# A change to a kernel

A Trainium2 kernel in raw Bass. Each change is traced through the code before it is run; then its result is given, and at the end why.

## The inputs

The reference program's inputs, by name, type and shape:

~~~text
x: float32 [1250, 1024]
src: int32 [20000]
dst: int32 [20000]
edge_type_8: int32 [20000]
L0_gnn_weight: float32 [8, 1024, 1024]
L0_gnn_root: float32 [1024, 1024]
L0_gnn_bias: float32 [1024]
L0_gnn_w_gate: float32 [2048, 1024]
L0_gnn_b_gate: float32 [1024]
L1_gnn_W: float32 [1024, 1024]
L1_gnn_b: float32 [1024]
~~~

## The kernel

This version passes the check below. Parts that the changes do not touch are left out, as marked.

~~~python
import concourse.bass as bass
from concourse import mybir
from contextlib import ExitStack
F32 = mybir.dt.float32
F32R = mybir.dt.float32r
F16 = mybir.dt.float16
BF16 = mybir.dt.bfloat16
I32 = mybir.dt.int32
I16 = mybir.dt.int16
ALU = mybir.AluOpType
ACT = mybir.ActivationFunctionType
AXIS_X = mybir.AxisListType.X
P = 128
N, D, R, E = 1250, 1024, 8, 20000
NT = (N + P - 1) // P
NPAD = NT * P
LAST = N - (NT - 1) * P
KT = D // P
HW = 512
EPART, ECOL = 125, E // 125
EROWS = ECOL // 2
NPAIR = (E // 2 + N // 2 + NT * (P - 1)) // P
ETILES = 2 * NPAIR
NKEY = NT * R
# ... lines 25 to 27 left out
UNITS_Y = 2 * R
TILES_BODY = 2 * NT
SUBSTEPS = 2 * TILES_BODY
YROWS = R * NPAD
NCOL = NPAD // 2
# ... lines 33 to 40 left out
PLACE_TILE = 19
PLACE_TILES = 5
# ... lines 43 to 49 left out
TURN0_STEP, TURN1_STEP = 412, 416
SUMS0_STEP, SUMS1_STEP = 219, 321
LEAD = 2
STEPS_GEMM = SUBSTEPS * (UNITS_Y + 4) // 2
STEPS_ALL = STEPS_GEMM + 2 * NT
def spread(start, end):
    steps = end - start
# ... lines 57 to 65 left out
        self.eng, self.sem, self.at = eng, sem, 0
    def link(self, ins):
        ins.then_inc(self.sem, 1)
        self.at = self.at + 1
        self.eng.wait_ge(self.sem, self.at)
# ... lines 71 to 77 stand in the diff
    hhi_d = dram("h_hi", (KT * P, D))
    hlo_d = dram("h_lo", (KT * P, D))
    rec_d = dram("records", (P * ETILES, 4), I32)
    edge_d = dram("edge_rows", (2, E), F16)
    ctx = ExitStack()
    with ctx:
# ... lines 84 to 86 left out
        for name, size in (("xt_hi", KT * NPAD * 4), ("xt_lo", KT * NPAD * 4), ("w_hi", 32 * KB), ("w_lo", 32 * KB),
# ... lines 88 to 91 left out
        def place(name, shape, dt, where, skip=0):
            return nc.alloc_sbuf_tensor_at(name, shape, dt, offset=at[where] + skip)
# ... lines 94 to 101 left out
        XHI = place("XHI", [P, KT * NPAD], F32R, "xt_hi")
        XLO = place("XLO", [P, KT * NPAD], F32R, "xt_lo")
        WHI = place("WHI", [P, 2 * KT * HW], F32R, "w_hi")
        WLO = place("WLO", [P, 2 * KT * HW], F32R, "w_lo")
        WORK = place("WORK", [P, 7 * D], F32, "work")
        SPHI = place("SPHI", [P, 2 * D], F32R, "split_hi")
        SPLO = place("SPLO", [P, 2 * D], F32R, "split_lo")
        STAGE = place("STAGE", [P, 2, HW], F32, "stage")
        ONEHOT = place("ONEHOT", [P, SLOTS, P], F32R, "onehot")
        xhi = XHI[:, :].rearrange("p (k n) -> p k n", k=KT)
        xlo = XLO[:, :].rearrange("p (k n) -> p k n", k=KT)
        rows_hi, rows_lo = (place(name, [P, KT * NPAD], F32, at_name)[:, :].rearrange("p (k n) -> p k n", k=KT)
                            for name, at_name in (("ROWS_HI", "xt_hi"), ("ROWS_LO", "xt_lo")))
        GCN = 2 * KT * HW
        gcn_hi = XHI[:, 0:GCN].rearrange("p (k n) -> p k n", k=KT)
        gcn_lo = XLO[:, 0:GCN].rearrange("p (k n) -> p k n", k=KT)
# ... lines 118 to 124 stand in the diff
        whi = WHI[:, :].rearrange("p (b k n) -> p b k n", b=2, k=KT)
        wlo = WLO[:, :].rearrange("p (b k n) -> p b k n", b=2, k=KT)
        hhi = WHI[:, :].rearrange("p (s n) -> p s n", s=KT)
# ... lines 128 to 130 left out
        HST_HI = place("HST_HI", [P, D], F32R, "stage")
        HST_LO = place("HST_LO", [P, D], F32R, "xt_hi", (UT + D) * 4)
        CIN = [place("CIN0", [P, NPAD], I16, "raw_w"), place("CIN1", [P, NPAD], I16, "stage")]
        U = WORK[:, 0:NT * HW].rearrange("p (g n) -> p g n", g=NT)
        COUNT = WORK[:, 0:NT * NPAD // 2].bitcast(I16).rearrange("p (g n) -> p g n", g=NT)
# ... lines 136 to 138 left out
        XIN = WORK[:, 5 * D:7 * D].rearrange("p (r n) -> p r n", r=2)
        ROOT = WORK[:, 6 * D:7 * D]
        USUM = place("USUM", [P, D], F32, "raw_w")[:, :]
# ... lines 142 to 145 left out
        GATE = [place("GATE", [P, D], F32, "split_hi", 4 * D)[:, :], WORK[:, 0:D]]
# ... lines 147 to 151 left out
        KEYHOT = place("KEYHOT", [P, 2, CHUNK, NKEY], F16, "split_hi")
# ... lines 153 to 156 left out
        DSTHOT = place("DSTHOT", [P, 4, NCOL], BF16, "split_hi")
        SRCHOT = place("SRCHOT", [P, 4, P], BF16, "split_hi", 4 * NCOL * 2)
        TALLY = place("TALLY", [P, 2, NCOL], I32, "split_lo")
        WORTH = place("WORTH", [P, ETILES], F32, "raw_w")
# ... lines 161 to 210 left out
        IDENT = small("IDENT", [P, P], F32)
        GROUP = small("GROUP", [1, NPAIR], I32)
        DINV = small("DINV", [P, NT], F32)
        SRC_LOC = place("SRC_LOC", [P, ETILES], F32, "early")
        CELL = place("CELL", [P, ETILES], F32, "early", 4 * ETILES)
        ADDR = place("ADDR", [EPART, ECOL], I32, "early", 8 * ETILES)
        COLS = place("COLS", [P, NCOL], F16, "early", 8 * ETILES + 4 * ECOL)
# ... lines 218 to 223 left out
        STATS = small("STATS", [P, 2, 6], F32)
# ... lines 225 to 230 left out
        PG = ctx.enter_context(nc.psum_tensor("PG", [P, 4, HW], F32))
        PM = ctx.enter_context(nc.psum_tensor("PM", [P, 4, HW], F32))
        def sem(name):
            return ctx.enter_context(nc.semaphore(name))
# ... lines 235 to 239 left out
        w_hi = sem("w_hi")
        w_split = sem("w_split")
        gemm_done = sem("gemm_done")
        evac_done = sem("evac_done")
        y_out = [sem(f"y_out{b}") for b in range(2)]
# ... lines 245 to 285 left out
        pair_done = sem("pair_done")
        pair_added = sem("pair_added")
        agg_out = sem("agg_out")
        u0_in = [sem(f"u0_in{b}") for b in range(4)]
        u0_summed = sem("u0_summed")
# ... lines 291 to 301 stand in the diff
        u_in = sem("u_in")
        gate_in = [sem(f"gate_in{b}") for b in range(2)]
        rows_in = sem("rows_in")
        gcn_in = [sem(f"gcn_in{c}") for c in range(4)]
# ... lines 306 to 343 left out
                return TANH_SECOND
            return TANH_ODD if t % 2 else TANH_MAIN
# ... lines 346 to 358 stand in the diff
            return 2 if t == 1 else 0
        def h_bank(t):
            return 0 if t == NT - 2 else 2
        def counts_of(d, b):
            if d == 0:
                return SPHI[:, 0:NPAD], SPLO[:, 0:NPAD]
            return XHI[:, b * NPAD:(b + 1) * NPAD], XLO[:, b * NPAD:(b + 1) * NPAD]
        def after(eng, s, value):
            if not (isinstance(value, int) and value <= 0):
                eng.wait_ge(s, value)
        @block.sync
        def _(sp):
            def load_slice(b, k, weight, h):
                sp.dma_start(wraw[:, b, k, :], weight[k * P:(k + 1) * P, h * HW:(h + 1) * HW]).then_inc(w_in[b][k], 16)
            def load_unit(n, b, weight, h):
                for k in range(KT):
                    sp.wait_ge(gemm_done, (n - 1) * NT + max(0, k - 1))
                    load_slice(b, k, weight, h)
            def load_x(t):
                if t >= 2:
                    sp.wait_ge(x_turned, 2 * (t - 1))
                rows = min(P, N - t * P)
                sp.dma_start(XIN[0:rows, t % 2, :], x[t * P:t * P + rows, :]).then_inc(x_in[t % 2], 16)
# ... lines 382 to 393 left out
            for h in range(2):
                for i in range(1 - h, R // 2):
                    for b in range(2):
                        weight = w_rel[bass.ds(2 * i + b, 1), :, :].rearrange("a p n -> (a p) n")
                        load_unit(2 * i + (b + h * R), b, weight, h)
            for n, (weight, h) in enumerate([(w_root, 0), (w_root, 1), (w_gate[D:2 * D], 0), (w_gate[D:2 * D], 1)]):
                load_unit(UNITS_Y + n, n % 2, weight, h)
# ... lines 401 to 407 stand in the diff
                after(sp, u_ready, t)
# ... lines 409 to 454 stand in the diff
                    sp.wait_ge(msg_split, 2 * NPAIR - 1)
                    sp.dma_start(USUM[:, 0:HW], agg_d[0:P, :]).then_inc(sums0_in, 16)
# ... lines 457 to 464 stand in the diff
            load_gate(1)
            load_u(3)
# ... lines 467 to 472 left out
            def load_c(d, b):
                after(sp, c_split, d - 1)
                sp.dma_start(CIN[b][:, :], count_d[:, bass.ds(d * NPAD, NPAD)]).then_inc(c_in[b], 16)
            def load_res(d, b):
                after(sp, out_ready, d - 1)
                sp.dma_start(res[b], x1_d[bass.ds(d * P, P), :]).then_inc(res_in[b], 16)
# ... lines 479 to 484 stand in the diff
                sp.dma_start(hlo[:, s, :].bitcast(F32), hlo_d[s * P:(s + 1) * P, :]).then_inc(h_in[s], 16)
            load_c(1, 1)
# ... lines 487 to 497 left out
        def _(pool):
# ... lines 499 to 553 left out
            pool.wait_ge(cells_added, NPAIR + AHEAD)
# ... lines 555 to 559 left out
            for run in range(2):
                for b in range(2):
                    pool.wait_ge(y_out[b], 16 * R * NT // 2 * (run + 1))
                pool.wait_ge(rows_free, run + 1)
                for tile in range(ETILES):
                    pair = tile // 2 + run * NPAIR
                    after(pool, msg_split if tile % 2 else pair_summed, pair - (SLOTS - 1))
                    pool.sem_inc(passed_pool, 1)
                    pool.indirect_dma_start(
                        out=raw[tile % (2 * SLOTS)], out_offset=None, in_=y_d[0:(run + 1) * YROWS, :],
                        in_offset=bass.IndirectOffsetOnAxis(ap=REC[:, tile, 0:1], axis=0),
                        bounds_check=(run + 1) * YROWS - 1, oob_is_err=False).then_inc(got[tile % (2 * SLOTS)], 16)
                if run == 0:
                    pool.wait_ge(pair_added, NPAIR)
# ... lines 574 to 587 stand in the diff
                nc.gpsimd.tensor_tensor(gcn_lo[:, k, cols], gcn_raw[:, k, cols], gcn_hi[:, k, cols].bitcast(F32),
                                        ALU.subtract).then_inc(gcn_split, 1)
            def rstd(t):
                pool.wait_ge(var_ready, t + 1)
                nc.gpsimd.tensor_tensor(RSTD[:, :], VAR[:, :], MINUS_HALF[:, 0:1], ALU.pow).then_inc(rstd_ready, 1)
            for k in range(KT // 2):
                gcn_low(0, k)
            rstd(0)
            for k in range(KT // 2, KT):
# ... lines 597 to 603 stand in the diff
        @block.tensor
        def _(pe):
            def turn_x(t):
# ... lines 607 to 609 left out
                for half in range(2):
                    g = 2 * t + half
                    bank = g % 4 if t < 4 else g % 2
                    after(pe, x_split, g - 3 if t < 5 else g - 1)
                    for j in range(4):
                        k = 4 * half + j
                        last = pe.transpose(PM[:, bank, j * P:(j + 1) * P], XIN[:, t % 2, k * P:(k + 1) * P], IDENT[:, :])
                    last.then_inc(x_turned, 1)
            def gemm(i, jt, b, first_unit=False):
                j, t = jt // NT, jt % NT
                q = i * TILES_BODY + jt
                bank = jt % 4
# ... lines 622 to 627 left out
                for k in range(4 * b, 4 * b + 4):
                    if first_unit and t == 0:
                        pe.wait_ge(w_split, k + 1)
                    for n, (lhs, rhs) in enumerate(((xhi, whi), (xhi, wlo), (xlo, whi))):
                        last = pe.matmul(PG[:, bank, :], lhs[:, k, t * P:(t + 1) * P], rhs[:, j % 2, k, :],
                                         start=(k == 0 and n == 0), stop=(k == KT - 1 and n == 2))
                if b == 1:
                    last.then_inc(gemm_done, 1)
            def count_pair(pair, n):
# ... lines 637 to 639 left out
                for e in range(2):
                    for h in range(2):
                        last = pe.matmul(PM[:, 2 * (n % 2) + h, 0:NCOL // 2], SRCHOT[:, (2 * n + e) % 4, :],
# ... lines 643 to 652 left out
            def turn_edges():
                pe.wait_ge(edge_cast, 1)
                pe.wait_ge(x_split, 2 * 4)
                for a in range(3):
                    for h in range(2):
                        last = pe.transpose(PM[0:EPART, 2, (2 * a + h) * EROWS:(2 * a + h + 1) * EROWS],
                                            EDGE_F[:, a, h * EPART:(h + 1) * EPART], IDENT[0:EROWS, 0:EROWS])
                last.then_inc(edge_turned, 1)
            def histogram(c):
                pe.wait_ge(chunk_ready, c + 1)
                after(pe, hist_taken, c)
                for e in range(CHUNK):
                    hot = LOCHOT[0:EPART, c % 2, e, :]
                    pe.matmul(PM[:, 2, e * NT:(e + 1) * NT], hot, GRPHOT[0:EPART, c % 2, e, :], start=True, stop=True)
                    last = pe.matmul(PM[:, 3, 0:NKEY], hot, KEYHOT[0:EPART, c % 2, e, :],
                                     start=(c == 0 and e == 0), stop=(c == CHUNKS - 1 and e == CHUNK - 1))
                last.then_inc(chunk_done, 1)
# ... lines 670 to 674 left out
            def look_up(c):
                pe.wait_ge(lanes_ready, c + 1)
                for e in range(CHUNK):
# ... lines 678 to 680 left out
                    for part in range(2):
                        last = pe.matmul(PM[:, 1 + e // 6, e % 6 * NKEY:(e % 6 + 1) * NKEY], hot, COUNT_16[:, part, :],
                                         start=(part == 0), stop=(part == 1))
                last.then_inc(looked_up, 1)
            def sort_matmuls(q):
# ... lines 686 to 691 left out
                c, part = divmod(q - PLACE_TILE, PLACE_TILES)
                if 0 <= c < CHUNKS and part == 1:
                    look_up(c)
            def turn_u0(t):
                pe.wait_ge(u0_summed, t + 1)
# ... lines 697 to 707 stand in the diff
                    pe.wait_ge(u0_split, t + 1)
# ... lines 709 to 720 stand in the diff
                        turn_u0(0)
                    gemm(s // SUBSTEPS, s % SUBSTEPS // 2, s % 2)
                    return
                t, h = divmod(s - STEPS_GEMM, 2)
# ... lines 725 to 727 left out
            def steps(start, end, pairs={}, pair_step=None):
                for s in range(start, end):
                    half_tile(s)
                    for pair in pairs.get(s, ()):
                        pair_step(pair, pair)
# ... lines 733 to 748 left out
            pe.wait_ge(cells_taken, NPAIR + AHEAD)
            pe.transpose(PM[:, 3, 0:P], DEG_MAX[:, 0:1].to_broadcast([P, P]), IDENT[:, :]).then_inc(deg_max_turned, 1)
            steps(RUN0_FROM, RUN1_FROM, RUN0_PAIRS, lambda pair, n: message_pair(pair, n % SLOTS, 0))
            steps(RUN1_FROM, TURN0_STEP, RUN1_PAIRS, lambda pair, n: message_pair(pair, n % SLOTS, 1))
            def turn_u(t):
                pe.wait_ge(u_ready, t + 1)
                after(pe, u_split, t)
                for k in range(KT // 2):
                    last = pe.transpose(PM[:, 0, k * P:(k + 1) * P], USUM[:, HW + k * P:HW + (k + 1) * P], IDENT[:, :])
                last.then_inc(u_turned, 1)
            def gate(t, h):
                bank = z_bank(t) + h
                pe.wait_ge(u_split, t + 1)
                if t < 2:
# ... lines 763 to 769 stand in the diff
                    s = h * (KT // 2) + k
                    if t == 0:
                        pe.wait_ge(w_split, (UNITS_Y + 5) * KT + s + 1)
                    for n, (lhs, rhs) in enumerate(((high, whi), (high, wlo), (low, whi))):
                        last = pe.matmul(PG[:, bank, :], lhs[:, k * P:(k + 1) * P], rhs[:, 1, s, :],
                                         start=(k == 0 and n == 0), stop=(k == KT // 2 - 1 and n == 2))
                if h == 1:
                    last.then_inc(z_done, 1)
            def turn_x1(t):
                pe.wait_ge(x1_ready, t + 1)
                after(pe, x1_split, t)
                for k in range(KT):
                    last = pe.transpose(PM[:, 2 + k // 4, (k % 4) * P:(k % 4 + 1) * P], X1[t % 2][:, k * P:(k + 1) * P], IDENT[:, :])
                last.then_inc(x1_turned, 1)
            def conv_in(t, h):
# ... lines 785 to 793 left out
                for k in range(KT):
                    if t == 0:
                        pe.wait_ge(gcn_split, h * KT + k + 1)
                    for n, (lhs, rhs) in enumerate(((high, gcn_hi), (high, gcn_lo), (low, gcn_hi))):
                        last = pe.matmul(PG[:, h_bank(t) + h, :], lhs[:, k * P:(k + 1) * P], rhs[:, k, h * HW:(h + 1) * HW],
                                         start=(k == 0 and n == 0), stop=(k == KT - 1 and n == 2))
                if h == 1:
                    last.then_inc(h_done, 1)
# ... lines 802 to 839 left out
            def conv(d, b, first):
# ... lines 841 to 844 left out
                for s in order:
# ... lines 846 to 856 left out
                    for n, part in enumerate(h_parts(s)):
                        for h in range(2):
                            last = pe.matmul(PG[:, 2 * b + h, :], c_hi[:, s * P:(s + 1) * P],
# ... lines 860 to 862 left out
            def conv_by_halves(d, b):
# ... lines 864 to 866 left out
                for h in range(2):
                    for s in range(KT + 2):
                        for n, part in enumerate(h_parts(s)):
                            last = pe.matmul(PG[:, 2 * b + h, :], c_hi[:, s * P:(s + 1) * P], part[:, h * HW:(h + 1) * HW],
# ... lines 871 to 886 left out
        def _(act):
            def x_high(t):
                for half in range(2):
                    g = 2 * t + half
                    act.wait_ge(x_turned, g + 1)
                    bank = g % 4 if t < 4 else g % 2
# ... lines 893 to 922 left out
            def scale_row(pair, slot, run):
                act.wait_ge(got[2 * slot], 16 * (run * NPAIR // SLOTS + pair // SLOTS + 1))
                nc.scalar.activation(raw[2 * slot], raw[2 * slot], ACT.Copy,
                                     scale=REC[:, 2 * pair, 1:2].bitcast(F32)).then_inc(row_scaled, 1)
            def msg_high(pair, slot, run):
                act.wait_ge(pair_summed, run * NPAIR + pair + 1)
                after(act, pair_done, run * NPAIR + pair + 1 - SLOTS)
                nc.scalar.activation(sp_hi[:, slot, :], raw[2 * slot + 1], ACT.Copy).then_inc(msg_hi, 1)
            def message(pair, run):
                if pair == 0:
                    scale_row(0, 0, run)
                if pair + 1 < NPAIR:
                    scale_row(pair + 1, (pair + 1) % SLOTS, run)
                msg_high(pair, pair % SLOTS, run)
            def take_counts(pair, n):
                act.wait_ge(cells_done, pair + (1 + AHEAD))
                act.wait_ge(cells_added, pair + (AHEAD - 1))
                nc.scalar.activation(TALLY[:, n % 2, :].rearrange("p (h n) -> p h n", h=2),
# ... lines 941 to 952 stand in the diff
                    evac(i, jt)
                if STEPS_GEMM - 2 <= s < STEPS_ALL - 2:
                    u0_high((s - STEPS_GEMM + 2) // 2)
# ... lines 956 to 967 stand in the diff
                                act.wait_ge(src_fields, 2)
                                src_hot(0)
                                src_hot(1)
                            take_counts(pair, pair)
                            if pair + 2 < NPAIR:
                                src_hot(pair + 2)
                        else:
                            message(pair, run)
# ... lines 976 to 992 left out
            def gcn_high(h):
                cols = slice(h * HW, (h + 1) * HW)
                for k in range(KT):
                    act.wait_ge(gcn_in[2 * h + k // (KT // 2)], 16)
                    nc.scalar.activation(gcn_hi[:, k, cols], gcn_raw[:, k, cols], ACT.Copy).then_inc(gcn_high_done, 1)
            def u_high(t):
# ... lines 999 to 1001 left out
                nc.scalar.activation(u_parts(t)[0], PM[:, 0, :], ACT.Copy).then_inc(u_hi, 1)
# ... lines 1003 to 1007 left out
            def h_high(t, d0, d1):
                act.wait_ge(h_done, t + 1)
                act.wait_ge(dinv_ready, 1)
                for half, d_ap in ((0, d0), (1, d1)):
                    nc.scalar.activation(d_ap, PG[:, h_bank(t) + half, :], ACT.Copy, scale=DINV[:, bass.ds(t, 1)]).then_inc(h_hi, 1)
            def x1_high(t):
# ... lines 1014 to 1020 left out
                for half in range(2):
                    nc.scalar.activation(x1_parts(t)[0][:, half * HW:(half + 1) * HW], PM[:, 2 + half, :], ACT.Copy).then_inc(x1_hi, 1)
                act.dma_start(x1_d[bass.ds(t * P, P), :], X1[t % 2]).then_inc(x1_out[t % 2], 16)
            def h_store(t):
                act.wait_ge(h_split, t + 1)
                act.dma_start(hhi_d[bass.ds(t * P, P), :], HST_HI[:, :].bitcast(F32)).then_inc(h_out, 16)
                act.dma_start(hlo_d[bass.ds(t * P, P), :], HST_LO[:, :].bitcast(F32)).then_inc(h_out, 16)
            def staged_h(t):
                if t == 0:
                    act.wait_ge(mixed, 2)
                after(act, h_out, t * 32)
                h_high(t, HST_HI[:, 0:HW], HST_HI[:, HW:D])
            u_high(0)
# ... lines 1034 to 1047 stand in the diff
            x1_high(0)
            gcn_high(1)
            for i in range(NT - 3):
# ... lines 1051 to 1066 left out
            def store(d, b, rows):
                act.wait_ge(out_ready, d + 1)
                if rows == P:
                    act.dma_start(out[bass.ds(d * P, P), :], result[b]).then_inc(out_done[b], 16)
                else:
                    act.dma_start(out[d * P:N, :], result[b][0:rows, :]).then_inc(out_done[b], 16)
# ... lines 1073 to 1080 left out
        def _(dve):
# ... lines 1082 to 1084 left out
            def x_low(t):
                for half in range(2):
# ... lines 1087 to 1090 left out
                    bank = g % 4 if t < 4 else g % 2
# ... lines 1092 to 1222 left out
            def sort_step(q):
# ... lines 1224 to 1244 left out
                elif q >= PLACE_TILE:
                    c, part = divmod(q - PLACE_TILE, PLACE_TILES)
# ... lines 1247 to 1258 left out
            def count_setup():
# ... lines 1260 to 1277 left out
                for g in range(NT):
                    last = V.tensor_copy(COUNT[:, g, g * P:(g + 1) * P], IDENT[:, :])
                link(last)
            def count_hot(pair, n):
                dve.wait_ge(cells_done, pair + (AHEAD - 1))
                for e in range(2):
                    s = (2 * n + e) % 4
                    tile = bass.ds(pair * 2 + e, 1)
                    last = V.tensor_scalar(DSTHOT[:, s, :], COLS[:, :], CELL[:, tile], WORTH[:, tile], ALU.is_equal, ALU.mult)
# ... lines 1287 to 1289 left out
            def count_add(pair, n):
# ... lines 1291 to 1293 left out
                V.tensor_tensor(acc, acc, TALLY[:, n % 2, :].bitcast(I16), ALU.add).then_inc(cells_added, 1)
                dve.wait_ge(cells_added, pair + 1 + AHEAD)
            def msg_sum(pair, slot, run):
                dve.wait_ge(got[2 * slot + 1], 16 * (run * NPAIR // SLOTS + pair // SLOTS + 1))
                dve.wait_ge(row_scaled, run * NPAIR + pair + 1)
                V.scalar_tensor_tensor(raw[2 * slot + 1], raw[2 * slot + 1], REC[:, 2 * pair + 1, 1:2].bitcast(F32),
                                       raw[2 * slot], ALU.mult, ALU.add).then_inc(pair_summed, 1)
                V.tensor_scalar(ONEHOT[:, slot, :], IOTA[:, 0:P], REC[:, 2 * pair, 2:3].bitcast(F32), None,
                                ALU.is_equal).then_inc(pair_ready, 1)
            def msg_low(pair, slot, run):
                dve.wait_ge(msg_hi, run * NPAIR + pair + 1)
                V.tensor_tensor(sp_lo[:, slot, :], raw[2 * slot + 1], sp_hi[:, slot, :].bitcast(F32),
                                ALU.subtract).then_inc(msg_split, 1)
            def msg_add(pair, n, run):
                g = group_of(pair)
                dve.wait_ge(pair_done, pair + (run * NPAIR + 1))
                acc = U[:, bass.ds(g, 1), :].rearrange("p a n -> p (a n)")
                V.tensor_tensor(acc, acc, PM[:, n % SLOTS, :], ALU.add).then_inc(pair_added, 1)
                dve.wait_ge(pair_added, pair + (run * NPAIR + 1))
            def count_step(pair):
# ... lines 1314 to 1316 left out
                if pair == NPAIR - 1:
# ... lines 1318 to 1322 left out
                msg_low(pair, pair % SLOTS, run)
            def last_adds(run):
                for pair in range(NPAIR - (SLOTS - 1), NPAIR):
# ... lines 1326 to 1353 stand in the diff
                        pair_step(pair)
                    if s % 2 == 0 and s % SUBSTEPS > 0:
                        w_low_next(s // SUBSTEPS, s % SUBSTEPS // 2 - 1)
                    if s >= STEPS_GEMM - 12:
                        upper_gate_work(s)
                    for pair in messages.get(s, ()):
                        message_step(pair, run)
# ... lines 1361 to 1381 left out
            for row in raw[:4]:
                last = V.memset(row, 0.0)
            last.then_inc(rows_free, 1)
# ... lines 1385 to 1394 left out
            V.tensor_scalar(REC[:, :, 0], REC[:, :, 0], float(YROWS), None, ALU.add).then_inc(rows_free, 1)
# ... lines 1396 to 1399 left out
            def make_u(t):
# ... lines 1401 to 1406 left out
                V.tensor_tensor(USUM[:, HW:D], U[:, t, :], ROOT[:, HW:D], ALU.add).then_inc(u_ready, 1)
            def u_low(t):
                high, low = u_parts(t)
                dve.wait_ge(u_hi, t + 1)
                V.tensor_tensor(low, PM[:, 0, :], high.bitcast(F32), ALU.subtract).then_inc(u_split, 1)
            def norm(y, ready, t):
                for h in range(2):
                    last = V.bn_stats(STATS[:, h, :], y[:, h * HW:(h + 1) * HW])
                link(last)
                norm_from_stats(y, ready, t)
            def norm_from_stats(y, ready, t):
                dve.sem_inc(passed_dve, 1)
                link(V.bn_aggr(MV[:, :], STATS[:, :, :].rearrange("p a b -> p (a b)")))
                V.tensor_scalar(VAR[:, :], MV[:, 1:2], EPS, None, ALU.add).then_inc(var_ready, 1)
                dve.wait_ge(rstd_ready, t + 1)
# ... lines 1422 to 1433 stand in the diff
            def less_rows(t):
                tanh = tanh_of(t)
                dve.wait_ge(tanh_done, t + 1)
                dve.wait_ge(rows_in, t * 16 + 16)
                link(V.tensor_tensor(tanh, tanh, XROWS, ALU.subtract))
            def blend(t):
                y, gate = X1[t % 2], GATE[t % 2]
                dve.wait_ge(z_read, t + 1)
                after(dve, x1_turned, t - 1)
                after(dve, x1_out[t % 2], t // 2 * 16)
                link(V.tensor_tensor(gate, gate, tanh_of(t), ALU.mult))
# ... lines 1445 to 1447 left out
            def h_low(t, high, low):
# ... lines 1449 to 1451 left out
                V.scalar_tensor_tensor(low[:, HW:D], PG[:, h_bank(t) + 1, :], sc, high[:, HW:D].bitcast(F32), ALU.mult,
                                       ALU.subtract).then_inc(h_split, 1)
            def x1_low(t):
# ... lines 1455 to 1457 left out
                V.tensor_tensor(low[:, HW:D], PM[:, 3, :], high[:, HW:D].bitcast(F32), ALU.subtract).then_inc(x1_split, 1)
# ... lines 1459 to 1462 left out
            steps(TURN0_STEP + 1, TURN1_STEP + 1)
            u_low(1)
            steps(TURN1_STEP + 1, STEPS_ALL + 2)
            make_u(2)
            gate_bias(0)
# ... lines 1468 to 1470 left out
            blend(0)
            gate_bias(1)
            make_z(1)
# ... lines 1474 to 1480 stand in the diff
                    u_low(3)
                else:
# ... lines 1483 to 1488 left out
                if i + 4 < NT:
                    x1_low(i + 1)
# ... lines 1491 to 1497 stand in the diff
            blend(NT - 1)
            h_low(NT - 3, HST_HI[:, :], HST_LO[:, :])
            x1_low(NT - 1)
            def counts_high(d, b):
# ... lines 1502 to 1505 left out
                after(dve, conv_done, d - 1)
                V.tensor_copy(counts_of(d, b)[0], CIN[b][:, :]).then_inc(c_high, 1)
            def counts_low(d, b):
                dve.wait_ge(c_high, d + 1)
                high, low = counts_of(d, b)
                V.tensor_tensor(low, CIN[b][:, :], high.bitcast(F32), ALU.subtract).then_inc(c_split, 1)
# ... lines 1512 to 1514 left out
            def finish(d, b):
# ... lines 1516 to 1521 left out
                for h in range(2):
                    last = V.scalar_tensor_tensor(y[:, h * HW:(h + 1) * HW], PG[:, 2 * b + h, :], DINV[:, bass.ds(d, 1)],
                                                  BIAS_GCN[:, h * HW:(h + 1) * HW], ALU.mult, ALU.add)
                last.then_inc(conv_read, 1)
# ... lines 1526 to 1529 left out
            def finish_halves(d, b):
# ... lines 1531 to 1533 left out
                for h in range(2):
# ... lines 1535 to 1539 left out
                    last = V.bn_stats(STATS[:, h, :], half)
# ... lines 1541 to 1578 left out
~~~

## The check

Each version is built for the chip and then run in the instruction-level simulator with its race detector on. The run must end, and the outputs must be finite and agree with the reference within bounds. A version can fail by a data race, a semaphore race, a deadlock, NaN or inf, wrong values, a read of memory that it has not written, or a refusal by the build. The simulator fills memory that was never written with NaN and refuses most reads of bytes that still belong to an earlier tile.

## Change 1, to the kernel above

~~~diff
--- before.py
+++ after.py
@@ -71,7 +71,7 @@
 def gnn_resnorm_kernel(nc, x, src, dst, edge_type, w_rel, w_root, b_root, w_gate, b_gate, w_gcn, b_gcn, out):
     def dram(name, shape, dt=F32):
         return nc.dram_tensor(name, shape, dt, kind="Internal").ap()
-    y_d = dram("y", ((UNITS_Y + 4) * NPAD, HW))
+    y_d = dram("y", ((UNITS_Y + 6) * NPAD, HW))
     agg_d = dram("agg", (NPAD, HW))
     x1_d = dram("x1", (NPAD, D))
     count_d = dram("edge_count", (P, NT * NPAD), I16)
@@ -118,7 +118,8 @@
         UT = GCN
         ut_hi, ut_lo = XHI[:, UT:UT + D], XLO[:, UT:UT + D]
         sp0_hi, sp0_lo = SPHI[:, 0:D], SPLO[:, 0:D]
-        BIAS_GATE = place("BIAS_GATE", [P, D], F32, "xt_lo", (UT + D) * 4)
+        BIAS_GATE = place("BIAS_GATE", [P, D], F32, "w_hi", 2 * D * 4)
+        GATE_UPPER = place("GATE_UPPER", [P, 2, D], F32, "w_hi")
         BIAS_GCN = place("BIAS_GCN", [P, D], F32, "xt_hi", 4 * NPAD * 4)
         wraw = place("WRAW", [P, 2 * KT * HW], F32, "w_lo")[:, :].rearrange("p (b k n) -> p b k n", b=2, k=KT)
         gcn_raw = place("GCNRAW", [P, GCN], F32, "xt_lo")[:, :].rearrange("p (k n) -> p k n", k=KT)
@@ -291,11 +292,9 @@
         u0_turned = sem("u0_turned")
         u0_hi = sem("u0_hi")
         u0_split = sem("u0_split")
-        z0_done = sem("z0_done")
-        z0_in = [sem(f"z0_in{b}") for b in range(3)]
-        z0_read = sem("z0_read")
-        z0_out = [sem(f"z0_out{b}") for b in range(2)]
-        Z0_STORED = (32 * (NT - 2), 64)
+        upper_done = sem("upper_done")
+        upper_taken = sem("upper_taken")
+        gate_set = sem("gate_set")
         bias_in = sem("bias_in")
         bias_gate_in = sem("bias_gate_in")
         sums0_in = sem("sums0_in")
@@ -346,13 +345,14 @@
         def u_parts(t):
             cols = slice(HW, D) if t == 1 else slice(0, HW)
             return SPHI[:, cols], SPLO[:, cols]
-        def node_slot(x_part, t, upper):
-            k = KT // 2 if upper else 0
-            return x_part[:, k:k + KT // 2, t * P:(t + 1) * P]
-        def z0_bank(t, h):
-            return 1 + (2 * t + h) % 3
-        def z0_slot(t, h):
-            return node_slot(rows_hi if h else rows_lo, t, True)
+        def turned_slot(x_part, t):
+            return x_part[:, KT // 2:KT, t * P:(t + 1) * P]
+        def row_slot(x_part, t):
+            if t < KT:
+                return x_part[:, t % 4, t // 4 * HW:(t // 4 + 1) * HW].rearrange("p (k n) -> p k n", k=2)
+            return x_part[:, 2 * (t - KT):2 * (t - KT) + 2, KT * P:NPAD]
+        def upper_bank(n):
+            return 1 + n % 3
         def x1_parts(t):
             return (sp0_hi, sp0_lo) if t == NT - 2 else (ut_hi, ut_lo)
         def z_bank(t):
@@ -401,7 +401,8 @@
             def load_gate_slice(b, s):
                 k, h = b * (KT // 2) + s % (KT // 2), s // (KT // 2)
                 sp.dma_start(wraw[:, b, s, :], w_gate[k * P:(k + 1) * P, h * HW:(h + 1) * HW]).then_inc(w_in[b][s], 16)
-            root_d, gate_d = (y_d[u * NPAD:(u + 2) * NPAD, :].rearrange("(h n) c -> n h c", h=2) for u in (UNITS_Y, UNITS_Y + 2))
+            root_d, gate_d, upper_d = (y_d[u * NPAD:(u + 2) * NPAD, :].rearrange("(h n) c -> n h c", h=2)
+                                       for u in (UNITS_Y, UNITS_Y + 2, UNITS_Y + 4))
             def load_root(t):
                 sp.dma_start(ROOT.rearrange("p (h n) -> p h n", h=2), root_d[bass.ds(t * P, P), :, :]).then_inc(u_in, 16)
             def load_u(t):
@@ -409,46 +410,42 @@
                 sp.dma_start(SUMS, agg_d[bass.ds(t * P, P), :]).then_inc(u_in, 16)
                 load_root(t)
             def load_gate(t):
-                sp.wait_ge(z0_out[t // (NT - 2)], Z0_STORED[t // (NT - 2)])
+                if t == 0:
+                    sp.wait_ge(pair_done, 2 * NPAIR)
+                    sp.wait_ge(upper_done, 2 * NT)
                 if t == 1:
                     sp.wait_ge(u_ready, 2)
+                for b in range(2):
+                    sp.wait_ge(y_out[b], 16 * ((UNITS_Y + 4) * NT // 2 + t + 1))
                 after(sp, mixed, t - 1)
-                sp.dma_start(GATE[t % 2].rearrange("p (h n) -> p h n", h=2), gate_d[bass.ds(t * P, P), :, :]).then_inc(gate_in[t % 2], 16)
+                for rows, part in ((GATE[t % 2], gate_d), (GATE_UPPER[:, t % 2, :], upper_d)):
+                    sp.dma_start(rows.rearrange("p (h n) -> p h n", h=2), part[bass.ds(t * P, P), :, :]).then_inc(gate_in[t % 2], 16)
             def load_rows(t):
                 after(sp, mixed, t)
                 rows = min(P, N - t * P)
                 sp.dma_start(XROWS[0:rows, :], x[t * P:t * P + rows, :]).then_inc(rows_in, 16)
             def load_u0(t):
-                sp.wait_ge(gemm_done, (UNITS_Y + 3) * NT + t + 1)
                 after(sp, u0_summed, t - 3)
-                sp.dma_start(node_slot(rows_hi, t, True),
-                             agg_d[t * P:(t + 1) * P, :].rearrange("p (k n) -> p k n", n=P)).then_inc(u0_in[t % 4], 16)
-                rows = y_d[(UNITS_Y * NT + t) * P:(UNITS_Y * NT + t + 1) * P, :]
-                sp.dma_start(node_slot(rows_lo, t, True), rows.rearrange("p (k n) -> p k n", n=P)).then_inc(u0_in[t % 4], 16)
-            def load_z0(t):
-                q = (UNITS_Y + 3) * NT + t
-                sp.wait_ge(u0_turned, t + 1)
-                after(sp, z0_read, 2 * (t - 3) + 1)
-                sp.wait_ge(y_out[t % 2], 16 * (q // 2 + 1))
-                for h in range(2):
-                    rows = y_d[((UNITS_Y + 2 + h) * NT + t) * P:((UNITS_Y + 2 + h) * NT + t + 1) * P, :]
-                    sp.dma_start(z0_slot(t, h), rows.rearrange("p (k n) -> p k n", n=P)).then_inc(z0_in[t % 3], 16)
+                for part, rows in ((rows_hi, agg_d[t * P:(t + 1) * P, :]),
+                                   (rows_lo, y_d[(UNITS_Y * NT + t) * P:(UNITS_Y * NT + t + 1) * P, :])):
+                    sp.dma_start(row_slot(part, t), rows.rearrange("p (k n) -> p k n", k=2)).then_inc(u0_in[t % 4], 16)
             for b in range(2):
                 sp.wait_ge(y_out[b], 16 * (UNITS_Y + 2) * NT // 2)
             sp.wait_ge(agg_out, 16)
             for t in range(NT):
+                sp.wait_ge(gemm_done, (UNITS_Y + 3) * NT + max(0, t - 1))
                 if t < KT:
-                    sp.wait_ge(gemm_done, (UNITS_Y + 3) * NT + max(0, t - 1))
                     load_gate_slice(0, t)
-                if t > 0:
-                    load_u0(t - 1)
-            load_z0(0)
-            load_u0(NT - 1)
-            for t in range(1, NT):
-                after(sp, z0_done, 2 * (t - 2))
-                if t <= KT:
-                    load_gate_slice(1, t - 1)
-                load_z0(t)
+                if t > 4:
+                    load_u0(t - 5)
+            for t in range(NT // 2):
+                sp.wait_ge(gemm_done, (UNITS_Y + 4) * NT)
+                load_u0(t + NT // 2)
+                load_gate_slice(1, t)
+            for t in range(NT // 2, NT):
+                sp.wait_ge(upper_done, 2 * (t - 2))
+                if t < KT:
+                    load_gate_slice(1, t)
                 if t == 5:
                     sp.wait_ge(msg_split, 2 * NPAIR - 2)
                     load_root(0)
@@ -457,8 +454,7 @@
                 if t == 7:
                     load_u(1)
             load_u(2)
-            for b in range(2):
-                sp.wait_ge(z0_out[b], Z0_STORED[b])
+            sp.wait_ge(upper_done, 2 * NT)
             sp.dma_start(BIAS_GATE[:, :], b_gate.partition_broadcast(P)).then_inc(bias_gate_in, 16)
             load_gate(0)
             load_rows(0)
@@ -479,6 +475,7 @@
             sp.wait_ge(tanh_done, NT)
             load_c(0, 0)
             sp.wait_ge(z_done, NT)
+            sp.wait_ge(gate_set, NT)
             for s in range(KT):
                 sp.wait_ge(h_out, 32 * (s + 1))
                 sp.dma_start(hhi[:, s, :].bitcast(F32), hhi_d[s * P:(s + 1) * P, :]).then_inc(h_in[s], 16)
@@ -574,14 +571,21 @@
                     pool.dma_start(agg_d[0:NPAD, :].rearrange("(g p) n -> p g n", p=P), U).then_inc(agg_out, 16)
                     pool.wait_ge(agg_out, 16)
                     bias_into_sums(1)
-            pool.wait_ge(z0_done, 2 * NT)
-            for b in range(2):
-                pool.wait_ge(z0_out[b], Z0_STORED[b])
-            for h in range(2):
-                for c in range(2):
-                    rows = w_gcn[c * (D // 2):(c + 1) * (D // 2), h * HW:(h + 1) * HW]
-                    pool.dma_start(gcn_raw[:, c * (KT // 2):(c + 1) * (KT // 2), h * HW:(h + 1) * HW],
-                                   rows.rearrange("(k p) n -> p k n", p=P)).then_inc(gcn_in[2 * h + c], 16)
+            def load_gcn(h, c):
+                rows = w_gcn[c * (D // 2):(c + 1) * (D // 2), h * HW:(h + 1) * HW]
+                pool.dma_start(gcn_raw[:, c * (KT // 2):(c + 1) * (KT // 2), h * HW:(h + 1) * HW],
+                               rows.rearrange("(k p) n -> p k n", p=P)).then_inc(gcn_in[2 * h + c], 16)
+            pool.wait_ge(u0_turned, NT)
+            load_gcn(0, 0)
+            pool.wait_ge(upper_done, 2 * NT)
+            load_gcn(0, 1)
+            load_gcn(1, 0)
+            load_gcn(1, 1)
+            def gate_sum(t):
+                gate = GATE[t % 2]
+                pool.wait_ge(gate_in[t % 2], t // 2 * 32 + 32)
+                link(nc.gpsimd.tensor_tensor(gate, gate, GATE_UPPER[:, t % 2, :], ALU.add))
+                nc.gpsimd.tensor_tensor(gate, gate, BIAS_GATE[:, :], ALU.add).then_inc(gate_set, 1)
             def gcn_low(h, k):
                 pool.wait_ge(gcn_high_done, h * KT + k + 1)
                 cols = slice(h * HW, (h + 1) * HW)
@@ -597,7 +601,10 @@
                 gcn_low(0, k)
             for k in range(KT):
                 gcn_low(1, k)
-            for t in range(1, 2 * NT):
+            for t in range(2, NT):
+                gate_sum(t)
+                rstd(t - 1)
+            for t in range(NT - 1, 2 * NT):
                 rstd(t)
             pool.wait_ge(count_out, 16)
             pool.wait_ge(agg_out, 16)
@@ -697,11 +704,12 @@
                 after(pe, u0_split, t)
                 if t == 0:
                     pe.wait_ge(evac_done, (UNITS_Y + 4) * NT - 3)
+                slot = row_slot(rows_hi, t)
                 for k in range(KT // 2):
-                    last = pe.transpose(PG[:, 0, k * P:(k + 1) * P], node_slot(rows_hi, t, True)[:, k, :], IDENT[:, :])
+                    last = pe.transpose(PG[:, 0, k * P:(k + 1) * P], slot[:, k // 2, k % 2 * P:(k % 2 + 1) * P], IDENT[:, :])
                 last.then_inc(u0_turned, 1)
             def gate_upper(t, h):
-                n, bank = 2 * t + h, z0_bank(t, h)
+                n, bank = 2 * t + h, upper_bank(2 * t + h)
                 if n == 0:
                     pe.wait_ge(w_split, (UNITS_Y + 5) * KT)
                 if h == 0:
@@ -709,12 +717,12 @@
                 if n < 3:
                     pe.wait_ge(evac_done, (UNITS_Y + 4) * NT - 2 + n)
                 else:
-                    pe.wait_ge(z0_read, n - 2)
+                    pe.wait_ge(upper_taken, n - 2)
                 for k in range(KT // 2):
                     for m, (lhs, rhs) in enumerate(((xhi, whi), (xhi, wlo), (xlo, whi))):
-                        last = pe.matmul(PG[:, bank, :], lhs[:, k, t * P:(t + 1) * P], rhs[:, 0, h * (KT // 2) + k, :],
+                        last = pe.matmul(PG[:, bank, :], turned_slot(lhs, t)[:, k, :], rhs[:, 0, h * (KT // 2) + k, :],
                                          start=(k == 0 and m == 0), stop=(k == KT // 2 - 1 and m == 2))
-                last.then_inc(z0_done, 1)
+                last.then_inc(upper_done, 1)
             def half_tile(s):
                 if s < STEPS_GEMM:
                     if s == STEPS_GEMM - 2:
@@ -763,7 +771,7 @@
                     if bank == 0:
                         pe.wait_ge(u0_split, NT)
                     else:
-                        pe.wait_ge(z0_read, 2 * NT)
+                        pe.wait_ge(upper_taken, 2 * NT)
                 after(pe, z_read, t if t > 2 else t - 1)
                 high, low = u_parts(t)
                 for k in range(KT // 2):
@@ -941,12 +949,15 @@
                                      PM[:, 2 * (n % 2):2 * (n % 2) + 2, 0:NCOL // 2], ACT.Copy).then_inc(cells_taken, 1)
             def u0_high(t):
                 act.wait_ge(u0_turned, t + 1)
-                nc.scalar.activation(node_slot(xhi, t, False), PG[:, 0, :].rearrange("p (k n) -> p k n", n=P), ACT.Copy).then_inc(u0_hi, 1)
-            def store_z0(t):
-                act.wait_ge(z0_read, 2 * t + 2)
-                for h in range(2):
-                    rows = y_d[((UNITS_Y + 2 + h) * NT + t) * P:((UNITS_Y + 2 + h) * NT + t + 1) * P, :]
-                    act.dma_start(rows.rearrange("p (k n) -> p k n", n=P), z0_slot(t, h)).then_inc(z0_out[t // (NT - 2)], 16)
+                nc.scalar.activation(turned_slot(xhi, t), PG[:, 0, :].rearrange("p (k n) -> p k n", n=P), ACT.Copy).then_inc(u0_hi, 1)
+            def take_upper(n):
+                act.wait_ge(upper_done, n + 1)
+                act.wait_ge(y_out[n % 2], 16 * ((UNITS_Y + 4) * NT // 2 + n // 2))
+                nc.scalar.activation(STAGE[:, n % 2, :], PG[:, upper_bank(n), :], ACT.Copy).then_inc(upper_taken, 1)
+            def store_upper(n):
+                row = ((UNITS_Y + 4 + n % 2) * NT + n // 2) * P
+                act.wait_ge(upper_taken, n + 1)
+                act.dma_start(y_d[row:row + P, :], STAGE[:, n % 2, :]).then_inc(y_out[n % 2], 16)
             def tile_end(s):
                 i, jt = (s // 2 - 1) // TILES_BODY, (s // 2 - 1) % TILES_BODY
                 if s <= STEPS_GEMM:
@@ -956,12 +967,13 @@
                 w_high_next(i, jt)
                 if s <= STEPS_GEMM:
                     store_y(i, jt)
-                if s >= STEPS_GEMM + 6:
-                    store_z0((s - STEPS_GEMM - 6) // 2)
             def steps(start, end, pairs={}, run=None):
                 for s in range(start, end):
                     if s % 2 == 0:
                         tile_end(s)
+                    if s > STEPS_GEMM:
+                        take_upper(s - STEPS_GEMM - 1)
+                        store_upper(s - STEPS_GEMM - 1)
                     for pair in pairs.get(s, ()):
                         if run is None:
                             if pair == 0:
@@ -1034,14 +1046,10 @@
             tanh_u(0)
             steps(TURN0_STEP + 1, TURN1_STEP + 1)
             u_high(1)
+            steps(TURN1_STEP + 1, STEPS_ALL + 1)
             for b in range(2):
-                act.wait_ge(y_out[b], 16 * (UNITS_Y + 4) * NT // 2)
+                act.wait_ge(y_out[b], 16 * (UNITS_Y + 6) * NT // 2)
             tanh_u(1)
-            steps(TURN1_STEP + 1, STEPS_ALL)
-            for t in range(NT - 3, NT):
-                store_z0(t)
-            for b in range(2):
-                act.wait_ge(z0_out[b], Z0_STORED[b])
             u_high(2)
             gcn_high(0)
             tanh_u(2)
@@ -1326,28 +1334,19 @@
                     msg_add(pair, pair, run)
             def u0_sum(t):
                 dve.wait_ge(u0_in[t % 4], 32 * (t // 4 + 1))
-                rows = node_slot(rows_hi, t, True)
-                V.tensor_tensor(rows, rows, node_slot(rows_lo, t, True), ALU.add).then_inc(u0_summed, 1)
+                rows = row_slot(rows_hi, t)
+                V.tensor_tensor(rows, rows, row_slot(rows_lo, t), ALU.add).then_inc(u0_summed, 1)
             def u0_low(t):
                 dve.wait_ge(u0_hi, t + 1)
-                V.tensor_tensor(node_slot(xlo, t, False), PG[:, 0, :].rearrange("p (k n) -> p k n", n=P),
-                                node_slot(xhi, t, False).bitcast(F32), ALU.subtract).then_inc(u0_split, 1)
-            def z0_add(t, h):
-                dve.wait_ge(z0_done, 2 * t + h + 1)
-                if h == 0:
-                    dve.wait_ge(z0_in[t % 3], 32 * (t // 3 + 1))
-                slot = z0_slot(t, h)
-                V.tensor_tensor(slot, PG[:, z0_bank(t, h), :].rearrange("p (k n) -> p k n", n=P), slot, ALU.add).then_inc(z0_read, 1)
+                V.tensor_tensor(turned_slot(xlo, t), PG[:, 0, :].rearrange("p (k n) -> p k n", n=P),
+                                turned_slot(xhi, t).bitcast(F32), ALU.subtract).then_inc(u0_split, 1)
             def upper_gate_work(s):
-                t, odd = divmod(s - (STEPS_GEMM - 12), 2)
+                t, odd = divmod(s - (STEPS_GEMM - 7), 2)
                 if 0 <= t < NT and not odd:
                     u0_sum(t)
                 t, odd = divmod(s - (STEPS_GEMM - 2), 2)
                 if 0 <= t < NT and odd:
                     u0_low(t)
-                t, h = divmod(s - (STEPS_GEMM + 2), 2)
-                if 0 <= t < NT:
-                    z0_add(t, h)
             def steps(start, end, pairs={}, pair_step=None, messages={}, run=None):
                 for s in range(start, end):
                     for pair in pairs.get(s, ()):
@@ -1422,12 +1421,14 @@
                 V.tensor_scalar(y, y, MV[:, 0:1], RSTD[:, 0:1], ALU.subtract, ALU.mult).then_inc(ready, 1)
             def gate_bias(t):
                 gate = GATE[t % 2]
-                dve.wait_ge(gate_in[t % 2], t // 2 * 16 + 16)
+                dve.wait_ge(gate_in[t % 2], 32)
                 if t == 0:
                     dve.wait_ge(bias_gate_in, 16)
-                link(V.tensor_tensor(gate, gate, BIAS_GATE[:, :], ALU.add))
+                link(V.tensor_tensor(gate, gate, GATE_UPPER[:, t % 2, :], ALU.add))
+                V.tensor_tensor(gate, gate, BIAS_GATE[:, :], ALU.add).then_inc(gate_set, 1)
             def make_z(t):
                 bank, gate = z_bank(t), GATE[t % 2]
+                dve.wait_ge(gate_set, t + 1)
                 dve.wait_ge(z_done, t + 1)
                 V.tensor_tensor(gate[:, 0:HW], PG[:, bank, :], gate[:, 0:HW], ALU.add)
                 V.tensor_tensor(gate[:, HW:D], PG[:, bank + 1, :], gate[:, HW:D], ALU.add).then_inc(z_read, 1)
@@ -1474,7 +1475,6 @@
             x1_low(0)
             make_u(3)
             for i in range(NT - 3):
-                gate_bias(i + 2)
                 make_z(i + 2)
                 if i == 0:
                     less_rows(1)
@@ -1491,7 +1491,6 @@
             less_rows(NT - 2)
             blend(NT - 2)
             x1_low(NT - 3)
-            gate_bias(NT - 1)
             make_z(NT - 1)
             x1_low(NT - 2)
             less_rows(NT - 1)
~~~

### Trace

1. Hunks, in order (NT=10, NPAD=1280, KT=8, STEPS_GEMM=400, STEPS_ALL=420).
 - `y_d` grows to 22 units of 1280 rows.
 - `BIAS_GATE` moves to `w_hi` bytes 8192..12287; new `GATE_UPPER` takes `w_hi` bytes 0..8191.
 - `z0_*` semaphores give way to `upper_done`, `upper_taken`, `gate_set`.
 - New `turned_slot`, `row_slot`, `upper_bank`.
 - SP: `upper_d`; `load_gate` sends two DMAs; `load_u0` starts earlier; `load_z0` goes; a `gate_set` wait precedes the `hhi` loads.
 - Pool: `load_gcn`, `gate_sum`, and a new `rstd` loop.
 - PE: transposes read `row_slot`; `gate_upper` reads `turned_slot`.
 - ACT: `take_upper` and `store_upper` through `STAGE`; `tanh_u(1)` runs later.
 - DVE: `z0_add` goes; `gate_bias` shrinks to tiles 0 and 1; `make_z` waits on `gate_set`.

2. Do early row loads overwrite x that unit 19 still reads? For tiles 0..3, `row_slot` is `x_part[:, t, 0:512]`, which holds node tiles 0..3. `load_u0(0)` runs at SP trip 5 behind `gemm_done` 190+4=194, so those four tiles are done. `load_u0(4)` runs at trip 9 behind 198 and covers columns 512..1023, node tiles 4..7, also done. Tiles 5..9 wait for 200. Tiles 8 and 9 use k 0:2 and 2:4 of columns 1024:1280, shape [P,2,256], matching the k=2 rearrange. The ten slots are disjoint.

3. Do the turned results collide? `turned_slot` uses k 4..7, rows use k 0..3. `u0_high(0)` writes node tile 0 while PE runs tile 9; its transpose followed `u0_summed`, hence `gemm_done` 194. Later transposes are issued behind the last gemm, and the Trainium skill states that PE matmuls complete in program order. Transpose index `slot[:, k // 2, k % 2 * P:...]` covers 512 columns for k=0..3. This closes.

4. Semaphores of the loads: `u0_in[t%4]` gets 32 per tile, and `after(sp, u0_summed, t - 3)` keeps one tile per semaphore in flight. `u0_sum(t)` sits at DVE step 393+2t, `turn_u0(0)` at PE step 398. `u0_sum(0)` needs `gemm_done` 194, reached by PE step 387. `u0_sum(9)` is at step 411. No cycle here.

5. Upper banks: n=0 uses bank 1, n=1 bank 2, n=2 bank 3, each behind `evac_done` 198, 199, 200. n=3 waits `upper_taken` 1. ACT takes n at step n+401, so n=0 at 401 and n=19 at 420, inside `steps(..., STEPS_ALL + 1)`. `take_upper(n)` needs `upper_done` n+1 from the preceding PE step. The extra `tile_end(420)` skips `evac` and `u0_high`; the body of `w_high_next(10, 9)` is left out, though DVE already ran `w_low_next` with that pair.

6. `STAGE` reuse: `take_upper(0)` waits `y_out[0]` 1600, all gemm stores. n=18 waits 16*(100+9). One store per semaphore is in flight, so multiples of 16 mean landed data. The final count is 16*110=1760, matching `(UNITS_Y + 6) * NT // 2`, which stands before `tanh_u(1)`. `load_gate(t)` waits 16*(100+t+1), exactly the stores n=2t and 2t+1. Rows of units 20 and 21 match `upper_d`.

7. Is the gcn load too early? `load_gcn(0, 0)` covers floats 0..3583 of `xt_lo`, below 5120 where turned low parts start. `u0_turned` 10 implies all rows are summed. The other three wait `upper_done` 20, after the last reader of `turned_slot(xlo, 9)`.

8. New homes in `w_hi`: `GATE_UPPER` and `BIAS_GATE` lie in bytes 0..12287, inside `whi[:, 0]` (16384 bytes), read last by `gate_upper`. Both loads stand behind `upper_done` 20. Lower gate matmuls read `rhs[:, 1, s, :]`, outside. `hhi` loads wait `gate_set` 10; two DVE and eight Pool increments give 10.

9. Removed waits: `load_gate(0)` writes `GATE[0]` in `split_hi`; `pair_done` 2*NPAIR now covers the message matmuls. `GATE[1]` overlays `WORK[:, 0:D]` behind `u_ready` 2. Refill of either half waits `mixed` t-1, hence the blend of tile t-2.

10. Pool order: `gate_sum(2)` then `rstd(1)`, up to `gate_sum(9)`, `rstd(8)`, then `rstd(9)` on. `gate_sum(t)` needs blend t-2, whose `rstd` is earlier. No deadlock. The operands are fp32 SBUF tensors, legal on GpSimd. The Pool binding of `link` is left out.

11. Who can raise `gate_set`? DVE does for tiles 0 and 1, `V.tensor_tensor(...).then_inc(gate_set, 1)`; Pool does for 2..9. `make_z(1)` waits `gate_set` 2 directly after `gate_bias(1)`, whose second add has no `link`; this wait is its only fence. Can Pool supply the second count? `gate_sum(2)` needs `gate_in[0]` 64, from `load_gate(2)`, which waits `mixed` 1. `mixed` 1 comes with `blend(0)`, and `gate_bias(1)` comes after `blend(0)` on DVE. So that wait does not order it.

12. Do other Pool waits order it? Before `gate_sum(2)` stands `gcn_low(1, 7)`, behind ACT's `gcn_high(1)`, behind `x1_high(0)`. That needs `x1_turned`, hence `x1_ready`. No norm call is printed between `blend(0)`, `gate_bias(1)`, `make_z(1)` and `x1_low(0)`, so tile 0's norm precedes `gate_bias(1)`. PE's `gate(2)` needs only `z_read` 1. That path is long but supplies no edge from `gate_bias(1)`.

13. Does SP supply one? Its `load_gate(2)` line is left out. If `load_u(4)` preceded it, `u_ready` 4 from `make_u(3)` would order everything. The printed start is `load_gate(1)` then `load_u(3)`, which suggests gate before u, but this is not settled. On the printed edges, counts from `gate_bias(0)` and `gate_sum(2)` can satisfy `make_z(1)`.

14. Later tiles: `gate_sum(3)` needs `mixed` 2, after `gate_bias(1)`, so from there `gate_set` has one order. `make_z(0)` is safe, since `gate_sum(2)` needs `blend(0)`.

15. Weighing: addresses, counts and the step schedule hold. The likely fault is `gate_set` fed by two engines, with the wait for 2 open to different increments; in timing the Pool is far behind, so values would stay right and only the race detector would object. The forecast is a semaphore race, moderated by the unseen SP lines.

Verdict before the run: it fails with a semaphore race (chance of passing: 46 in 100).

### Result

The version failed with a semaphore race.

~~~text
SemaphoreRace: Pool (I-3224) increments semaphore 189:gate_set from 2 to 3 and is not ordered after DVE (I-23738)'s wait for it >= 2, which can be met by DVE (I-23736) (incremented it to 2) and also by this update: on hardware the wait may pass after either.
~~~

## Trying a fix

Steps 11 to 13 already found it: DVE I-23736 is the second add of `gate_bias(1)`, I-23738 the wait in `make_z(1)`, and Pool I-3224 the last add of `gate_sum(2)`. The repair tried here puts Pool's increment after DVE's second.

~~~diff
--- before.py
+++ after.py
@@ -584,4 +584,5 @@
             def gate_sum(t):
                 gate = GATE[t % 2]
+                pool.wait_ge(gate_set, t)
                 pool.wait_ge(gate_in[t % 2], t // 2 * 32 + 32)
                 link(nc.gpsimd.tensor_tensor(gate, gate, GATE_UPPER[:, t % 2, :], ALU.add))
~~~

Pool now adds to `gate_set` only once it stands at `t`, so each increment follows those that an earlier `make_z` wait counted. `gate_bias(1)` needs no Pool work beyond `rstd(0)`, and for later tiles Pool waits on its own finished adds, so no cycle appears on the printed lines. The total stays 10 for SP. What remains is a second fault hidden by the first, most likely behind left-out `load_gate` calls or in reused buffers. Chance of passing: 82 in 100.

The patched version passed the check.

The run confirms the order put before Pool's increment and shows no cycle; the patched version was not run on a chip. The patch cures the race. For `t` above 2 the added wait counts Pool's own earlier add and orders nothing between the engines. It gives up the overlap of `gate_sum(2)`'s first add with `gate_bias(1)`; the wait could stand after that `link` (not run). The forecast's remark on `rstd(0)` rests on left-out norm lines.

## Why change 1 failed

An increment that a wait did not count is safe when it is ordered after that wait, or after the increments that the wait counted. The change gave `gate_set` two writers and `make_z` a wait on it, and left the handover from DVE to Pool with neither order. Before the change DVE made every gate sum itself, behind `link`, and no shared count stood between it and Pool.

Chip harm is unclear. An early pass would let `make_z(1)` read `GATE[1]` before the second add is visible, and the Trainium skill (VectorE) says the drain does not make such a read safe. Pool would first have to overtake DVE (not run).

The trace in hindsight. The forecast was right. Step 11 decided it, and steps 12 and 13 looked for another edge and printed none.

One clause of step 1 is false: `load_u0` does not start earlier. Its first load stood behind `gemm_done` 191 and now stands behind 194, as step 2 itself computes, and `u0_sum(0)` moves from DVE step 388 to 393. The forecast did not rest on that clause.

Step 13 rested on the left-out place of `load_gate(2)` and guessed that it came before `load_u(4)`; the result settles that no ordering edge exists. Step 12 inferred the place of the norm from unprinted lines. Step 15's remark on timing was an estimate; the reported increment from 2 to 3 agrees with Pool being later in that run. Step 5 left the body of `w_high_next` open, and the patched version, which keeps that code, closes it for the simulator.

To carry over. When a change splits one semaphore's increments between two engines, check for each wait that the other engine's next increment is ordered after that wait or after the increments that the wait counts, not merely after some earlier instruction of the waiting engine.
